# A change to a kernel

A Trainium2 kernel in raw Bass. Each change is traced through the code before it is run; then its result is given, and at the end why.

## The inputs

From the reference program:

~~~python
kernel_name = 'mk_seq_preln_d1_jaxref_r4_f75eec'
_drawn_inputs = setup_inputs
def setup_inputs(seed: int=0):
    np.random.seed(seed)
    _w = jnp.asarray
    def _L0_attn_setup():
        import jax, jax.numpy as jnp
        import numpy as np
        D_IN = 256
        D_OUT = 256
        key = jax.random.key(seed)
        kx, kq, kk, kv = jax.random.split(key, 4)
        x = jax.random.normal(kx, (4, 512, D_IN), dtype=jnp.float32)
        s = 1.0 / np.sqrt(D_IN)
        Wq = jax.random.uniform(kq, (D_IN, D_OUT), jnp.float32, -s, s)
        Wk = jax.random.uniform(kk, (D_IN, D_OUT), jnp.float32, -s, s)
        Wv = jax.random.uniform(kv, (D_IN, D_OUT), jnp.float32, -s, s)
        return {'x': x, 'Wq': Wq, 'Wk': Wk, 'Wv': Wv}
    _L0_attn_in = _L0_attn_setup()
    def _L0_ffn_setup():
        import jax, jax.numpy as jnp
        import numpy as np
        B, S, H = (2, 512, 256)
        E_ROUTED = 8
        TOP_K = 2
        I = 512
        key = jax.random.key(seed)
        ks = jax.random.split(key, 9)
        s = 0.02
        return {'x': jax.random.normal(ks[0], (B, S, H), dtype=jnp.float32), 'shared_gate': jax.random.normal(ks[1], (I, H), dtype=jnp.float32) * s, 'shared_up': jax.random.normal(ks[2], (I, H), dtype=jnp.float32) * s, 'shared_down': jax.random.normal(ks[3], (H, I), dtype=jnp.float32) * s, 'gate_w': jax.random.normal(ks[4], (E_ROUTED, H, I), dtype=jnp.float32) * s, 'up_w': jax.random.normal(ks[5], (E_ROUTED, H, I), dtype=jnp.float32) * s, 'down_w': jax.random.normal(ks[6], (E_ROUTED, I, H), dtype=jnp.float32) * s, 'router_w': jax.random.normal(ks[7], (E_ROUTED, H), dtype=jnp.float32) * s, 'routing_bias': jnp.zeros((E_ROUTED,), dtype=jnp.float32)}
    _L0_ffn_in = _L0_ffn_setup()
    _d = {'L0_attn_x': _L0_attn_in['x'], 'L0_attn_Wq': _L0_attn_in['Wq'], 'L0_attn_Wk': _L0_attn_in['Wk'], 'L0_attn_Wv': _L0_attn_in['Wv'], 'L0_ffn_shared_gate': _L0_ffn_in['shared_gate'], 'L0_ffn_shared_up': _L0_ffn_in['shared_up'], 'L0_ffn_shared_down': _L0_ffn_in['shared_down'], 'L0_ffn_gate_w': _L0_ffn_in['gate_w'], 'L0_ffn_up_w': _L0_ffn_in['up_w'], 'L0_ffn_down_w': _L0_ffn_in['down_w'], 'L0_ffn_router_w': _L0_ffn_in['router_w'], 'L0_ffn_routing_bias': _L0_ffn_in['routing_bias']}
    _x0 = _d['L0_attn_x']
    _d['L0_attn_x'] = jax.random.normal(jax.random.fold_in(jax.random.key(seed), 1), (8, 512, 256), dtype=_x0.dtype)
    del _x0
    return _d
def setup_inputs(seed=0):
    import zlib
    import numpy as np
    out = dict(_drawn_inputs(seed))
    spreads = {'L0_ffn_routing_bias': (0.0, 0.8)}
    factors = {'L0_ffn_gate_w': 3.398,
     'L0_ffn_up_w': 3.355,
     'L0_ffn_down_w': 3.355,
     'L0_ffn_router_w': 3.923,
     'L0_ffn_shared_gate': 2.858,
     'L0_ffn_shared_up': 2.692,
     'L0_ffn_shared_down': 2.703}
    for name, (base, spread) in spreads.items():
        noise = np.random.default_rng([zlib.crc32(name.encode()), seed]).standard_normal(out[name].shape)
        drawn = base * np.exp(spread * noise) if base else spread * noise
        out[name] = jnp.asarray(drawn.astype(out[name].dtype))
    for name, factor in factors.items():
        out[name] = (out[name] * factor).astype(out[name].dtype)
    return out
~~~

## The kernel

This version passes the check below. Parts that the changes do not touch are left out, as marked.

~~~python
from contextlib import ExitStack
import concourse.bass as bass
from concourse import mybir
F32 = mybir.dt.float32
F16 = mybir.dt.float16
BF16 = mybir.dt.bfloat16
I32 = mybir.dt.int32
ALU = mybir.AluOpType
ACT = mybir.ActivationFunctionType
X = mybir.AxisListType.X
ds = bass.ds
P = 128
B, S, D = 8, 512, 256
T = B * S
E, TOPK, I = 8, 2, 512
NB = S // P
KD = D // P
KI = I // P
NP = NB * (NB + 1) // 2
TT = 256
TILES = (TOPK * T - E) // TT + E
EPS = 1e-5
WS = 16.0
NEG = -1e30
MAT = KD * I
WJ = 3 * MAT
CH = WJ // 4
CHUNKS = 4
REG = T + TT
SPARE = E * REG
ROWS = (E + 1) * REG
RW = 2 * D + 2 * (1 + E)
RC = RW // 2
SHARED = T // TT
def wait(eng, sem, value):
    if isinstance(value, int) and value <= 0:
        return
    eng.wait_ge(sem, value)
def gate(eng, sem, value, passed):
    if isinstance(value, int) and value <= 0:
        return
    eng.wait_ge(sem, value)
    eng.sem_inc(passed, 1)
class Chain:
    def __init__(self, eng, sem, per, run):
        self.eng, self.sem, self.per, self.run, self.k = eng, sem, per, run, 0
    def then(self, ins):
        ins.then_inc(self.sem, 1)
        self.k += 1
        assert self.k <= self.per
        return ins
    def last(self):
        self.eng.wait_ge(self.sem, self.run * self.per + self.k)
def build(nc, x, wq_t, wk_t, wv, w_all, router, bias, out):
    with ExitStack() as ctx:
        ctx.enter_context(nc.allow_low_precision(reason="sums of whole numbers below 2^24, written as int32"))
        def sb(name, width, dt):
            return ctx.enter_context(nc.sbuf_tensor(name, [P, width], dt))
        def sem(name):
            return ctx.enter_context(nc.semaphore(name))
        rows = nc.dram_tensor("rows", [ROWS, RC], I32, kind="Internal").ap()
# ... lines 62 to 103 left out
        ix8 = sb("ix8", NB * E, mybir.dt.uint32)
        idxf = sb("idxf", TOPK * NB, F32)
        one_hot = sb("one_hot", TOPK * NB * E, F32)
        wv_ = sb("wv_", NB * E, F32)
        den = sb("den", NB, F32)
# ... lines 109 to 113 left out
        pos = sb("pos", NB * E, F32)
        pm = sb("pm", TOPK * NB * E, F32)
        sidx = sb("sidx", TOPK * NB, I32)
        aux = sb("aux", 2 * 2 * (1 + E), I32)
        start_tab = sb("start_tab", TILES, I32)
# ... lines 119 to 127 left out
        bank = [ctx.enter_context(nc.psum_tensor(f"bank{i}", [P, 512], F32)) for i in range(8)]
        G, U, Y = [bank[0], bank[2]], [bank[1], bank[3]], bank[4]
        PT0, PT1, PT2 = bank[5], bank[6], bank[7]
        T_BANK, V_BANK, S_BANK, PV_BANK = (PT0, PT1), (PT2, U[1]), (G[1], PT0, PT1, PT2), (PT1, PT2)
        LG_BANK, PX_BANK = PT0, PT0
# ... lines 133 to 144 left out
        dump_in = sem("dump_in")
        ln1, ln2 = sem("ln1"), sem("ln2")
        rstd1_rdy, rstd2_rdy = sem("rstd1_rdy"), sem("rstd2_rdy")
        xn_put = sem("xn_put")
        xn2_put = sem("xn2_put")
# ... lines 150 to 164 left out
        x1_put = sem("x1_put")
        lg_mm, lg_read = sem("lg_mm"), sem("lg_read")
        r_exp, r_dve = sem("r_exp"), sem("r_dve")
        px_mm, px_dve = sem("px_mm"), sem("px_dve")
# ... lines 169 to 182 left out
        R_STEPS = 13
        LN1_STEPS, LN2_STEPS = 7, 6
        T_STEPS = 20
        ZERO_ROWS, ROWS_PER = 32, TOPK * NB * 16
        R_MASK = 7
        AW = 2 * (1 + E)
        def at(q):
            return q * (q + 1) // 2
        P32_AT, PHL_AT = (0, P, 4 * P, 0), (0, 8 * P, 2 * P, 8 * P)
        def blk(t3):
            return t3.rearrange("p (n d) -> p n d", n=NB)
        def w_ap(j, part, off, n):
            return w[:, ds(j * (2 * WJ) + (part * WJ + off), n)]
        PASSES = ((0, 0), (0, 1), (1, 0))
        block = ctx.enter_context(nc.Block())
        @block.sync
        def _(sp):
# ... lines 200 to 206 left out
                         wv.rearrange("(k p) d -> p k d", p=P)).then_inc(qk_in, 16)
            sp.dma_start(tt[:, 1024:1024 + 2 * KD * E].bitcast(F32).rearrange("p (k d) -> p k d", k=KD),
                         router.rearrange("(k p) d -> p k d", p=P)).then_inc(small_in, 16)
            sp.dma_start(biases[:, 0:E], bias.partition_broadcast(P)).then_inc(small_in, 16)
            def w_load(chunk, slot):
                gate(sp, w_lo, chunk - 1, sp_past)
                sp.dma_start(wst[:, slot * CH:(slot + 1) * CH],
                             w_all[:, ds(chunk * CH, CH)]).then_inc(w_in[slot], 16)
            w_load(0, 0)
            w_load(1, 1)
            def x_load(b, done):
                sp.dma_start(blk(x1[:, b * NB * D:(b + 1) * NB * D]),
                             x[b * S:(b + 1) * S, :].rearrange("(n p) d -> p n d", p=P)).then_inc(done, 16)
            x_load(1, x_second)
            def xn_transpose(b):
                gate(sp, s_mm, NB * b, sp_past)
                gate(sp, xn_lo, b + 1, sp_past)
                sp.dma_start_transpose(xnt[:, :].rearrange("p (n r) -> p n r", r=P),
                                       xnrow[:, :]).then_inc(xnt_in, 16)
            xn_transpose(0)
            for b in range(2, B):
                x_load(b, x_rest)
            sp.wait_ge(c_dve, 2)
            sp.dma_start(out[T:T + TT, :].rearrange("(a p) d -> p a d", p=P),
                         p32[:, 0:2 * D].rearrange("p (a d) -> p a d", a=2)).then_inc(dump_in, 16)
            for chunk in (2, 3, 4, 5):
                w_load(chunk, chunk % 2)
            def out_base(b):
                gate(sp, y_read, 2 * b + 2, sp_past)
                sp.dma_start(out[ds(b * S, S), :].rearrange("(n p) d -> p n d", p=P),
                             blk(x1[:, ds(b * (NB * D), NB * D)])).then_inc(out_done, 16)
            def xn2_transpose(b, par, last=False):
                if last:
                    sp.wait_ge(s_mm, NB * B)
                else:
                    gate(sp, gu_mm, 4 * b, sp_past)
                dst = xnt if last else xn2t
                for h2 in range(2):
                    gate(sp, xn2_lo, b * 2 + (h2 + 1), sp_past)
                    sp.dma_start_transpose(
                        dst[:, h2 * 8 * P:(h2 + 1) * 8 * P].rearrange("p (n r) -> p n r", r=P),
                        xnrow[:, h2 * 4 * D:(h2 + 1) * 4 * D]).then_inc(xn2t_in, 16)
                sp.dma_start(xrow[par][:, :].rearrange("p (n c) -> p n c", n=NB)[:, :, 0:2 * D],
                             xnrow[:, :].rearrange("p (n c) -> p n c", n=NB)).then_inc(xrow_in, 16)
            def batch(b, par, first=False, final=False):
                if not first:
                    xn2_transpose(b - 1, 1 - par)
                g = b * CHUNKS + CHUNKS + 2
                for q in range(NB):
                    part = slice(2 * P * at(q), 2 * P * at(q + 1))
                    gate(sp, pv_mm, 2 * b, sp_past)
                    gate(sp, p_lo, NB * b + q + 1, sp_past)
                    sp.dma_start_transpose(ptr[:, part].rearrange("p (n r) -> p n r", r=P),
                                           phl[:, PHL_AT[q]:PHL_AT[q] + 2 * P * (q + 1)]).then_inc(pt_in[q], 16)
                w_load(g, 0)
                if not final:
                    xn_transpose(b + 1)
                w_load(g + 1, 1)
                if not final:
                    w_load(g + 2, 0)
                if not final:
                    w_load(g + 3, 1)
                else:
                    xn2_transpose(b, par, last=True)
                if not first:
                    out_base(b - 1)
            batch(0, 0, first=True)
            sp.wait_ge(rows_in, ZERO_ROWS)
            with sp.Fori(1, B - 2, 2) as b:
                for s in range(2):
                    batch(b + s, (1 + s) % 2)
            batch(B - 1, (B - 1) % 2, final=True)
            def load_tile(n, slot, read, used):
                row = sp.value_load(start_tab[0:1, ds(n, 1)], min_val=0, max_val=ROWS - TT)
                gate(sp, gu_mm, read, sp_past)
                sp.dma_start_transpose(
                    xt[:, slot * 4 * TT:(slot + 1) * 4 * TT].rearrange("p (c r) -> p c r", r=TT),
                    rows[ds(row, TT), 0:D].bitcast(F16)).then_inc(xt_in[slot], 16)
                gate(sp, y_out, used, sp_past)
                sp.dma_start(aux[:, slot * AW:(slot + 1) * AW].rearrange("p (a c) -> p a c", a=2),
                             rows[ds(row, TT), D:RC].rearrange("(a p) c -> p a c", p=P)
                             ).then_inc(ax_in[slot], 16)
            sp.wait_ge(tab, T_STEPS)
            sp.wait_ge(rows_in, ZERO_ROWS + B * ROWS_PER)
            load_tile(0, 0, 2 * SHARED - 4, 0)
            load_tile(1, 1, 2 * SHARED - 4, 0)
            out_base(B - 1)
            with sp.Fori(2, TILES - 2, 2) as n:
# ... lines 295 to 299 left out
        def _(pool):
            cc = nc.gpsimd
            steps = [0]
            def const(ins):
                ins.then_inc(c_rdy, 1)
                steps[0] += 1
            def const_wait():
                pool.wait_ge(c_rdy, steps[0])
# ... lines 308 to 330 left out
            const_wait()
            def rstd_of(i, lns, steps, run, rdy):
                pool.wait_ge(lns, run * steps + 6)
                cc.tensor_tensor(rstd[i][:, :], ve[i][:, :], halves[:, :], ALU.pow).then_inc(rdy, 1)
            def xn_low(b):
                pool.wait_ge(xn_hi, b + 1)
                cc.tensor_tensor(xnrow[:, :].rearrange("p (n c) -> p n c", n=NB)[:, :, D:2 * D], blk(xn32[:, :]),
                                 xnrow[:, :].rearrange("p (n c) -> p n c", n=NB)[:, :, 0:D],
                                 ALU.subtract).then_inc(xn_lo, 1)
            def w_low(g, slot, j, c):
                gate(pool, w_hi, g + 1, pool_past)
                cc.tensor_tensor(w[:, ds(j * (2 * WJ) + (WJ + c * CH), CH)], wst[:, slot * CH:(slot + 1) * CH],
                                 w[:, ds(j * (2 * WJ) + c * CH, CH)], ALU.subtract).then_inc(w_lo, 1)
            def put_idx(b, par):
                if par == 0:
                    pool.wait_ge(rows_in, ZERO_ROWS)
                cc.tensor_copy(xrow[par][:, :].bitcast(I32).rearrange("p (n c) -> p n c", n=NB)[:, :, D],
                               tokidx[:, ds(b * NB, NB)]).then_inc(idx_put, 1)
            def scatter(b, par, k):
                gate(pool, sidx_rdy, b + 1, pool_past)
                gate(pool, xrow_in, b * 16 + 16, pool_past)
                gate(pool, idx_put, b + 1, pool_past)
                for n in range(NB):
                    cc.indirect_dma_start(
                        rows, bass.IndirectOffsetOnAxis(ap=sidx[:, k * NB + n:k * NB + n + 1], axis=0),
                        xrow[par][:, n * RW:(n + 1) * RW].bitcast(I32), None).then_inc(rows_in, 16)
            rstd_of(0, ln1, LN1_STEPS, 0, rstd1_rdy)
            pool.wait_ge(c_dve, 1)
            pool.wait_ge(c_pad, 1)
            for a in range(2):
                zero = xrow[0][:, a * RW:(a + 1) * RW].bitcast(I32)
                cc.dma_start(rows.rearrange("(e r) c -> r e c", e=E + 1)[a * P:(a + 1) * P],
                             zero.unsqueeze(1).to_broadcast([P, E + 1, RC])).then_inc(rows_in, 16)
            xn_low(0)
            for c in range(CHUNKS):
                w_low(c, c % 2, 0, c)
            def batch(b, par, first=False, final=False):
                g = b * CHUNKS + CHUNKS
                if not final:
                    rstd_of(0, ln1, LN1_STEPS, b + 1, rstd1_rdy)
                w_low(g, 0, b + 1, 0)
                if not final:
                    xn_low(b + 1)
                w_low(g + 1, 1, b + 1, 1)
                if not first:
                    put_idx(b - 1, 1 - par)
                if final:
                    rstd_of(1, ln2, LN2_STEPS, b, rstd2_rdy)
                if not first:
                    scatter(b - 1, 1 - par, 0)
                if not final:
                    rstd_of(1, ln2, LN2_STEPS, b, rstd2_rdy)
                if not first:
                    scatter(b - 1, 1 - par, 1)
                w_low(g + 2, 0, b + 1, 2)
                w_low(g + 3, 1, b + 1, 3)
            batch(0, 0, first=True)
            with pool.Fori(1, B - 2, 2) as b:
                for s in range(2):
                    batch(b + s, (1 + s) % 2)
            batch(B - 1, (B - 1) % 2, final=True)
            for q in range(NB):
                pool.wait_ge(pt_in[q], 16 * B)
            cc.iota(tio.rearrange("p (t e) -> p t e", t=TILES), pattern=[[1, TILES], [0, E]],
                    base=0, channel_multiplier=0, **imp).then_inc(tio_rdy, 1)
            put_idx(B - 1, (B - 1) % 2)
            for k in range(TOPK):
                scatter(B - 1, (B - 1) % 2, k)
            def y_add(n, slot, cnt):
                gate(pool, y_read, n + (SHARED + 1), pool_past)
                gate(pool, ax_in[slot], cnt, pool_past)
                gate(pool, y_out, n * 32, pool_past)
                for a in range(2):
                    cc.indirect_dma_start(
                        out, bass.IndirectOffsetOnAxis(
                            ap=aux[:, slot * AW + a * (1 + E):slot * AW + a * (1 + E) + 1], axis=0),
                        ysb[:, (slot * 2 + a) * D:(slot * 2 + a + 1) * D], None,
                        compute_op=ALU.add).then_inc(y_out, 16)
            pool.wait_ge(out_done, 16 * B)
            pool.wait_ge(dump_in, 16)
            y_add(0, 0, 16)
            with pool.Fori(1, TILES - 1, 2) as n:
                for s in range(2):
                    y_add(n + s, (1 + s) % 2, n * 8 + (8 + 16 * s))
        @block.scalar
        def _(act):
            a = nc.scalar
            def copy(o, i, scale=1.0):
                return a.activation(o, i, ACT.Copy, scale=scale)
# ... lines 420 to 422 left out
            copy(rw[:, 0:KD * E], tt[:, 1024:1024 + 2 * KD * E].bitcast(F32), WS).then_inc(prep_hi, 1)
            def w_split(g, slot, cnt, j, c):
                piece = wst[:, slot * CH:(slot + 1) * CH]
                act.wait_ge(w_in[slot], cnt)
                copy(piece, piece, WS).then_inc(w_scaled, 1)
                gate(act, w_scaled, g + 1, act_past)
                copy(w[:, ds(j * (2 * WJ) + c * CH, CH)], piece).then_inc(w_hi, 1)
            def xn_normalise(b):
                gate(act, ln1, b * LN1_STEPS + LN1_STEPS, act_past)
                if not (isinstance(b, int) and b < 2):
                    gate(act, xn2_lo, b * 2 - 2, act_past)
                for i in range(NB):
                    ins = a.activation(xn32[:, i * D:(i + 1) * D], x1[:, ds(b * (NB * D) + i * D, D)],
                                       ACT.Identity, scale=rstd[0][:, i:i + 1], bias=nmr[:, i:i + 1])
                ins.then_inc(xn_put, 1)
            def xn_high(b):
                act.wait_ge(xn_put, b + 1)
                if isinstance(b, int) and b < 2:
                    wait(act, xnt_in, 16 * b)
                else:
                    gate(act, xn2t_in, 32 * b - 32, act_past)
                    act.wait_ge(xrow_in, 16 * b - 16)
                copy(xnrow[:, :].rearrange("p (n c) -> p n c", n=NB)[:, :, 0:D], blk(xn32[:, :])).then_inc(xn_hi, 1)
# ... lines 446 to 448 left out
            copy(wm[:, 0:KD * D], PT0[:, :], WS).then_inc(prep_hi, 1)
            for c in range(CHUNKS):
                w_split(c, c % 2, 16 * (c // 2 + 1), 0, c)
            def ffn_half(t, half, inline=False):
                tanh(t, half, inline)
                split_h(t, half, inline)
            def tanh(t, half, inline=False):
                act.wait_ge(gu_mm, t * 2 + half + 1)
                if not inline:
                    act.wait_ge(f_lo, t * 2 - 2 + half + 1)
                a.activation(th[:, half * 512:(half + 1) * 512], G[half][:, :], ACT.Tanh,
                             scale=0.5 / WS).then_inc(f_tanh, 1)
            def split_h(t, half, inline=False):
                act.wait_ge(f_h, t * 2 + half + 1)
                if not inline:
                    act.wait_ge(dn_mm, t * 2 - 2 + half + 1)
                copy(h[:, half * 512:(half + 1) * 512], th[:, half * 512:(half + 1) * 512]).then_inc(f_hi, 1)
            def xn2_high(b, par, h2):
                act.wait_ge(xn2_put, NB * b + 2 * h2 + 2)
                copy(xnrow[:, :].rearrange("p (n c) -> p n c", n=NB)[:, 2 * h2:2 * h2 + 2, 0:D],
                     blk(xn32[:, :])[:, 2 * h2:2 * h2 + 2]).then_inc(xn2_hi, 1)
            def batch(b, par, first=False, final=False):
                for m in range(KD):
                    act.wait_ge(t_mm, KD * b + m + 1)
                    if first:
                        act.wait_ge(prep_lo, 3)
                    wait(act, s_mm, NB * b)
                    copy(tt[:, m * S:(m + 1) * S], T_BANK[m][:, :]).then_inc(t_hi, 1)
                for m in range(2):
                    if not first:
                        xn2_high(b - 1, 1 - par, m)
                    act.wait_ge(v_mm, 2 * b + m + 1)
                    wait(act, pv_mm, 2 * b)
                    copy(v[:, m * S:(m + 1) * S], V_BANK[m][:, :]).then_inc(v_hi, 1)
                for q in range(NB):
                    n = (q + 1) * P
                    sbank = S_BANK[q]
                    act.wait_ge(s_nm, NB * b + q + 1)
                    if q == 0:
                        wait(act, x1_put, NB * b)
                        if first:
                            act.wait_ge(dump_in, 16)
                    if q == 3:
                        act.wait_ge(p_lo, NB * b + 2)
                    a.activation(p32[:, P32_AT[q]:P32_AT[q] + n], sbank[:, 0:n], ACT.Exp,
                                 bias=nm[:, q:q + 1], scale=1.0 / (16.0 * WS),
                                 accum_out=sums[:, q:q + 1]).then_inc(s_exp, 1)
                    act.wait_ge(s_exp, NB * b + q + 1)
                    if q == 3:
                        act.wait_ge(pt_in[1], 16 * b + 16)
                    else:
                        wait(act, pt_in[3 if q == 1 else q], 16 * b)
                    copy(phl[:, PHL_AT[q]:PHL_AT[q] + n], p32[:, P32_AT[q]:P32_AT[q] + n]).then_inc(p_hi, 1)
                if not first:
                    act.wait_ge(lg_read, b)
                    a.activation(ez[:, :], z[:, :], ACT.Exp, scale=-1.0).then_inc(r_exp, 1)
                    tanh(2 * b - 2, 0, inline=True)
                w_split(b * CHUNKS + CHUNKS, 0, 32 * b + 48, b + 1, 0)
                if not first:
                    split_h(2 * b - 2, 0, inline=True)
                    tanh(2 * b - 2, 1, inline=True)
                if not final:
                    xn_normalise(b + 1)
                if not first:
                    split_h(2 * b - 2, 1, inline=True)
                if not final:
                    xn_high(b + 1)
                if not first and not final:
                    tanh(2 * b - 1, 0)
                w_split(b * CHUNKS + (CHUNKS + 1), 1, 32 * b + 48, b + 1, 1)
                if not first and not final:
                    tanh(2 * b - 1, 1)
                    split_h(2 * b - 1, 0)
                    split_h(2 * b - 1, 1)
                w_split(b * CHUNKS + (CHUNKS + 2), 0, 32 * b + 64, b + 1, 2)
                w_split(b * CHUNKS + (CHUNKS + 3), 1, 32 * b + 64, b + 1, 3)
            batch(0, 0, first=True)
            with act.Fori(1, B - 2, 2) as b:
                for s in range(2):
                    batch(b + s, (1 + s) % 2)
            batch(B - 1, (B - 1) % 2, final=True)
            ffn_half(SHARED - 3, 0)
            for h2 in range(2):
                xn2_high(B - 1, (B - 1) % 2, h2)
            ffn_half(SHARED - 3, 1)
            act.wait_ge(lg_read, B)
            a.activation(ez[:, :], z[:, :], ACT.Exp, scale=-1.0).then_inc(r_exp, 1)
            for t in (SHARED - 2, SHARED - 1):
                for half in range(2):
                    ffn_half(t, half)
            def y_copy(n, slot, cnt, free):
                j = act.value_load(w_tab[0:1, ds(n, 1)], min_val=0, max_val=E)
                gate(act, ax_in[slot], cnt, act_past)
                gate(act, y_out, free, act_past)
                gate(act, dn_mm, n * 2 + (2 * SHARED + 2), act_past)
                for c in range(2):
                    ins = a.activation(ysb[:, (slot * 2 + c) * D:(slot * 2 + c + 1) * D], Y[:, c * D:(c + 1) * D],
                                       ACT.Copy, scale=aux[:, :].bitcast(F32)[
                                           :, ds(j + (slot * AW + c * (1 + E)), 1)])
                ins.then_inc(y_read, 1)
            def tile(n, before=None):
                ffn_half(n + SHARED, 0)
                if before is not None:
                    y_copy(n - 1, *before)
                ffn_half(n + SHARED, 1)
# ... lines 554 to 562 left out
        def _(dve):
# ... lines 564 to 568 left out
            def low(o, full, hi, scale=None):
                if scale is None:
                    return d.tensor_tensor(o, full, hi, ALU.subtract)
                return d.scalar_tensor_tensor(out=o, in0=full, scalar=scale, in1=hi, op0=ALU.mult, op1=ALU.subtract)
            def stats_of(i, lns, steps, run, src, chain=None):
                c = Chain(dve, lns, steps, run)
                for n in range(NB):
                    ins = d.bn_stats(stats[:, 6 * n:6 * n + 6], src(n))
                c.then(ins)
                aggregate(i, c)
                return c
            def aggregate(i, c):
                gate(dve, c.sem, c.run * c.per + 1, dve_past)
                for n in range(NB):
                    c.then(d.bn_aggr(mv[i][:, 2 * n:2 * n + 2], stats[:, 6 * n:6 * n + 6]))
                c.last()
                c.then(d.tensor_scalar(ve[i][:, :], mv[i][:, :].rearrange("p (n c) -> p n c", c=2)[:, :, 1],
                                       EPS, None, ALU.add))
            def shift_of(run, c):
                dve.wait_ge(rstd1_rdy, run + 1)
                c.then(d.scalar_tensor_tensor(out=nmr[:, :], in0=mv[0][:, :].rearrange("p (n c) -> p n c", c=2)[:, :, 0],
                                              scalar=-1.0, in1=rstd[0][:, :], op0=ALU.mult, op1=ALU.mult))
            def x_of(b):
                return lambda i: x1[:, ds(b * (NB * D) + i * D, D)]
# ... lines 593 to 607 left out
            def read_logits(r):
                dve.wait_ge(lg_mm, r + 1)
                d.scalar_tensor_tensor(out=z[:, :], in0=LG_BANK[:, 0:NB * E], scalar=1.0 / WS, in1=biases[:, :],
                                       op0=ALU.mult, op1=ALU.add).then_inc(lg_read, 1)
# ... lines 612 to 625 left out
            def one_hots(r, c):
                c.then(d.tensor_copy(idxf[:, :].rearrange("p (k n) -> p k n", k=TOPK),
                                     ix8[:, :].rearrange("p (n e) -> p e n", e=E)[:, 0:TOPK, :])); c.last()
                c.then(d.tensor_tensor(b3(one_hot), eidx[:, :].unsqueeze(1).to_broadcast([P, TOPK * NB, E]),
                                       idxf[:, :].unsqueeze(2).to_broadcast([P, TOPK * NB, E]), ALU.is_equal)); c.last()
                c.then(d.tensor_tensor(mask[:, :], one_hot[:, 0:NB * E], one_hot[:, NB * E:2 * NB * E], ALU.add))
                assert c.k == R_MASK
            def weights(r, par, c):
                mxk = mx8[:, :].rearrange("p (n e) -> p e n", e=E)
                c.last()
                c.then(d.tensor_tensor(den[:, :], mxk[:, 0, :], mxk[:, 1, :], ALU.add))
                c.then(d.tensor_tensor(wv_[:, :], pr[:, :], mask[:, :], ALU.mult)); c.last()
                c.then(d.reciprocal(rden[:, :], den[:, :]))
                c.then(d.tensor_reduce(msum[:, :], mask[:, :].rearrange("p (n e) -> p e n", n=NB), X, ALU.add)); c.last()
                if par == 0:
                    dve.wait_ge(rows_in, ZERO_ROWS)
                c.then(d.scalar_tensor_tensor(
                    out=xrow[par][:, :].bitcast(F32).rearrange("p (n c) -> p n c", n=NB)[:, :, D + 1:RC],
                    in0=b3(wv_), scalar=1.0 / WS, in1=rden[:, :].unsqueeze(2).to_broadcast([P, NB, E]),
                    op0=ALU.mult, op1=ALU.mult))
                c.then(d.tensor_tensor(cum[:, :], cum[:, :], msum[:, :], ALU.add)); c.last()
                assert c.k == c.per, c.k
            def places(r):
                dve.wait_ge(px_mm, r + 1)
                d.tensor_tensor(pos[:, :], PX_BANK[:, 0:NB * E], base[:, :], ALU.add).then_inc(px_dve, 1)
                d.tensor_copy(cumh[:, :], cum[:, :]).then_inc(px_dve, 1)
                dve.wait_ge(px_dve, r * 3 + 2)
                d.tensor_tensor(pm[:, :].rearrange("p (k m) -> p k m", k=TOPK),
                                pos[:, :].unsqueeze(1).to_broadcast([P, TOPK, NB * E]),
                                one_hot[:, :].rearrange("p (k m) -> p k m", k=TOPK), ALU.mult).then_inc(px_dve, 1)
                dve.wait_ge(px_dve, r * 3 + 3)
                dve.wait_ge(rows_in, ROWS_PER * r + ZERO_ROWS)
                d.tensor_reduce(sidx[:, :], b3(pm), X, ALU.add).then_inc(sidx_rdy, 1)
            def ffn_half(t, half):
                g, u = G[half], U[half]
                tb = th[:, half * 512:(half + 1) * 512]
                dve.wait_ge(f_tanh, t * 2 + half + 1)
                d.scalar_tensor_tensor(out=tb, in0=tb, scalar=1.0, in1=g[:, :], op0=ALU.add,
                                       op1=ALU.mult).then_inc(f_sg, 1)
                dve.wait_ge(f_sg, t * 2 + half + 1)
                d.scalar_tensor_tensor(out=tb, in0=tb, scalar=0.5 / (WS * WS), in1=u[:, :], op0=ALU.mult,
                                       op1=ALU.mult).then_inc(f_h, 1)
            def ffn_low(t, half):
                tb = th[:, half * 512:(half + 1) * 512]
                dve.wait_ge(f_hi, t * 2 + half + 1)
                low(h[:, (2 + half) * 512:(3 + half) * 512], tb, h[:, half * 512:(half + 1) * 512]).then_inc(f_lo, 1)
            def add_shared(t, blk0):
                dve.wait_ge(dn_mm, t * 2 + 2)
                o = x1[:, ds(blk0 * D, 2 * D)]
                d.scalar_tensor_tensor(out=o, in0=Y[:, :], scalar=1.0 / WS, in1=o, op0=ALU.mult,
                                       op1=ALU.add).then_inc(y_read, 1)
            def ln2_put(b, h2):
                if h2 == 0:
                    dve.wait_ge(xn_lo, b + 2 if not isinstance(b, int) or b < B - 1 else B)
                    dve.wait_ge(rstd2_rdy, b + 1)
                for i in (2 * h2, 2 * h2 + 1):
                    d.tensor_scalar(xn32[:, i * D:(i + 1) * D], x_of(b)(i), mv[1][:, 2 * i:2 * i + 1],
                                    rstd[1][:, i:i + 1], ALU.subtract, ALU.mult).then_inc(xn2_put, 1)
            def ln2_low(b, par, h2):
                dve.wait_ge(xn2_hi, 2 * b + h2 + 1)
                r0 = xnrow[:, :].rearrange("p (n c) -> p n c", n=NB)[:, 2 * h2:2 * h2 + 2]
                low(r0[:, :, D:2 * D], blk(xn32[:, :])[:, 2 * h2:2 * h2 + 2], r0[:, :, 0:D]).then_inc(xn2_lo, 1)
            def batch(b, par, first=False, final=False):
                if not first:
                    ln2_put(b - 1, 0)
                for m in range(KD):
                    dve.wait_ge(t_hi, KD * b + m + 1)
                    low(tt[:, (KD + m) * S:(KD + m + 1) * S], T_BANK[m][:, :],
                        tt[:, m * S:(m + 1) * S]).then_inc(t_lo, 1)
                if not first:
                    ln2_put(b - 1, 1)
                for m in range(2):
                    if not first:
                        ln2_low(b - 1, 1 - par, m)
                    dve.wait_ge(v_hi, 2 * b + m + 1)
                    low(v[:, (2 + m) * S:(3 + m) * S], V_BANK[m][:, :],
                        v[:, m * S:(m + 1) * S]).then_inc(v_lo, 1)
                if not final:
                    c1 = stats_of(0, ln1, LN1_STEPS, b + 1, x_of(b + 1))
                def p_low(q):
                    n = (q + 1) * P
                    dve.wait_ge(p_hi, NB * b + q + 1)
                    low(phl[:, PHL_AT[q] + n:PHL_AT[q] + 2 * n], p32[:, P32_AT[q]:P32_AT[q] + n],
                        phl[:, PHL_AT[q]:PHL_AT[q] + n]).then_inc(p_lo, 1)
                for q in range(NB):
                    n = (q + 1) * P
                    dve.wait_ge(s_mm, NB * b + q + 1)
                    if q == 0:
                        wait(dve, s_exp, NB * b)
                    d.tensor_reduce(mx[:, q:q + 1], S_BANK[q][:, 0:n], X, ALU.max).then_inc(s_max, 1)
                    dve.wait_ge(s_max, NB * b + q + 1)
                    d.tensor_scalar(nm[:, q:q + 1], mx[:, q:q + 1], -1.0 / (16.0 * WS), None,
                                    ALU.mult).then_inc(s_nm, 1)
                    if q:
                        p_low(q - 1)
                    if q == 1 and not final:
                        shift_of(b + 1, c1)
                if not first:
                    read_logits(b - 1)
                p_low(NB - 1)
                if not first:
                    ta, tb = 2 * b - 2, 2 * b - 1
                    ffn_half(ta, 0)
                    chain = route(b - 1)
                    ffn_low(ta, 0)
                    ffn_half(ta, 1)
                    one_hots(b - 1, chain)
                    ffn_low(ta, 1)
                    weights(b - 1, 1 - par, chain)
                    if not final:
                        ffn_half(tb, 0)
                    else:
                        places(b - 1)
                        add_shared(ta, b * NB - NB)
                dve.wait_ge(s_exp, NB * b + NB)
                d.tensor_scalar(s16[:, :], sums[:, :], WS, None, ALU.mult).then_inc(sum_dve, 1)
                dve.wait_ge(sum_dve, 2 * b + 1)
                d.reciprocal(rs[:, :], s16[:, :]).then_inc(sum_dve, 1)
                if not first and not final:
                    ffn_half(tb, 1)
                    places(b - 1)
                c2 = Chain(dve, ln2, LN2_STEPS, b)
                dve.wait_ge(sum_dve, 2 * b + 2)
                for h2 in range(2):
                    dve.wait_ge(pv_mm, 2 * b + h2 + 1)
                    for q in (2 * h2, 2 * h2 + 1):
                        o = x1[:, ds(b * (NB * D) + q * D, D)]
                        d.scalar_tensor_tensor(out=o, in0=PV_BANK[h2][:, (q % 2) * D:(q % 2 + 1) * D],
                                               scalar=rs[:, q:q + 1], in1=o, op0=ALU.mult,
                                               op1=ALU.add).then_inc(x1_put, 1)
                    gate(dve, x1_put, NB * b + 2 * h2 + 2, dve_past)
                    for q in (2 * h2, 2 * h2 + 1):
                        ins = d.bn_stats(stats[:, 6 * q:6 * q + 6], x_of(b)(q))
                    if h2 == 1 and not first and not final:
                        ffn_low(tb, 0)
                c2.then(ins)
                aggregate(1, c2)
                if not first and not final:
                    add_shared(ta, b * NB - NB)
                    ffn_low(tb, 1)
                if not first:
                    if not final:
                        add_shared(tb, b * NB - (NB - 2))
            batch(0, 0, first=True)
            dve.wait_ge(x_rest, (B - 2) * 16)
            with dve.Fori(1, B - 2, 2) as b:
                for s in range(2):
                    batch(b + s, (1 + s) % 2)
            batch(B - 1, (B - 1) % 2, final=True)
            ffn_half(SHARED - 3, 0)
            for h2 in range(2):
                ln2_put(B - 1, h2)
            ffn_low(SHARED - 3, 0)
            for h2 in range(2):
                ln2_low(B - 1, (B - 1) % 2, h2)
            ffn_half(SHARED - 3, 1)
            ffn_low(SHARED - 3, 1)
            read_logits(B - 1)
            chain = route(B - 1)
            one_hots(B - 1, chain)
            add_shared(SHARED - 3, T // P - NB - 2)
            ffn_half(SHARED - 2, 0)
            weights(B - 1, (B - 1) % 2, chain)
            places(B - 1)
            ffn_low(SHARED - 2, 0)
            ffn_half(SHARED - 2, 1)
            ffn_low(SHARED - 2, 1)
            c = Chain(dve, tab, T_STEPS, 0)
            r_ = lambda i: tf[0:1, i * E:(i + 1) * E]
            CNT, CF, INC, PREV, VAL, TMP, ONE = (r_(i) for i in range(7))
            t3 = lambda t_: t_[0:1, :].rearrange("p (t e) -> p t e", e=E)
            per_tile = lambda t_: t_.unsqueeze(1).to_broadcast([1, TILES, E])
            t1 = lambda i: p32[0:1, i * TILES:(i + 1) * TILES]
            dve.wait_ge(tio_rdy, 1)
            dve.wait_ge(cnt_mm, 1)
            c.then(d.tensor_copy(CNT, PT2[0:1, 0:E])); c.last()
            c.then(d.tensor_scalar(ti[0:1, :], CNT, float(TT - 1), None, ALU.add)); c.last()
            c.then(d.tensor_single_scalar(ti[0:1, :], ti[0:1, :], TT.bit_length() - 1, ALU.logical_shift_right)); c.last()
            c.then(d.tensor_copy(CF, ti[0:1, :])); c.last()
            c.then(d.memset(ONE, 1.0)); c.last()
            c.then(d.tensor_tensor_scan(INC, ONE, CF, 0.0, ALU.mult, ALU.add)); c.last()
            c.then(d.tensor_tensor(PREV, INC, CF, ALU.subtract)); c.last()
            c.then(d.scalar_tensor_tensor(out=TMP, in0=PREV, scalar=float(TT), in1=CNT, op0=ALU.mult,
                                          op1=ALU.add)); c.last()
            c.then(d.tensor_tensor(VAL, TMP, erow[0:1, 0:E], ALU.add)); c.last()
            c.then(d.tensor_tensor(t3(oh), t3(tio), per_tile(PREV), ALU.is_ge)); c.last()
            c.then(d.tensor_tensor(t3(ot), t3(tio), per_tile(INC), ALU.is_lt)); c.last()
            c.then(d.tensor_tensor(oh[0:1, :], oh[0:1, :], ot[0:1, :], ALU.mult)); c.last()
            c.then(d.tensor_tensor(t3(ot), t3(oh), per_tile(erow[0:1, E:2 * E]), ALU.mult)); c.last()
            c.then(d.tensor_reduce(w_tab[0:1, :], t3(ot), X, ALU.add)); c.last()
# ... lines 816 to 821 left out
            ffn_half(SHARED - 1, 0)
            add_shared(SHARED - 2, T // P - 4)
            ffn_low(SHARED - 1, 0)
            ffn_half(SHARED - 1, 1)
            ffn_low(SHARED - 1, 1)
            def tile(n, shared_before=False):
                t = n + SHARED
                ffn_half(t, 0)
                if shared_before:
                    add_shared(SHARED - 1, T // P - 2)
                ffn_low(t, 0)
                ffn_half(t, 1)
                ffn_low(t, 1)
            tile(0, True)
            with dve.Fori(1, TILES) as n:
                tile(n)
        @block.tensor
        def _(pe):
# ... lines 840 to 880 left out
            def logits(r, last=False):
                pe.wait_ge(xn2t_in, r * 32 + 32)
                src = xn4 if last else xn24
                for i in range(NB):
                    cnt = 0
                    for k in range(KD):
                        for xs, ws in PASSES:
                            ins = mm(LG_BANK[:, i * E:(i + 1) * E], src[:, i, xs * KD + k, :],
                                     rw[:, (ws * KD + k) * E:(ws * KD + k + 1) * E],
                                     start=(cnt == 0), stop=(cnt == 3 * KD - 1))
                            cnt += 1
                ins.then_inc(lg_mm, 1)
            def prefix(r):
                pe.wait_ge(r_dve, r * R_STEPS + R_MASK)
                mm(PX_BANK[:, 0:NB * E], tri[:, :], mask[:, :], start=True, stop=False)
                for i in range(NB - 1):
                    n = NB - 1 - i
                    mm(PX_BANK[:, (i + 1) * E:NB * E].rearrange("p (n e) -> p n e", e=E), ones[:, :],
                       mask[:, i * E:(i + 1) * E].unsqueeze(1).to_broadcast([P, n, E]),
                       start=False, stop=False)
                mm(PX_BANK[:, 0:NB * E].rearrange("p (n e) -> p n e", e=E), ones[:, :],
                   cumh[:, :].unsqueeze(1).to_broadcast([P, NB, E]), start=False, stop=True).then_inc(px_mm, 1)
# ... lines 903 to 917 left out
            def half_batch(src4, i):
                return lambda c: src4[:, 2 * i:2 * i + 2, c, :]
            def batch(b, first=False, final=False):
                pe.wait_ge(xnt_in, b * 16 + 16)
                wait(pe, x1_put, NB * b - 2)
# ... lines 923 to 959 left out
                if not first:
                    pe.wait_ge(s_exp, NB * b + 2)
                    logits(b - 1)
                    pe.wait_ge(w_lo, CHUNKS)
                    ta, tb = 2 * b - 2, 2 * b - 1
                    gate_up(ta, 0, 0, half_batch(xn24, 0), True, covered=True)
                    pe.wait_ge(v_lo, 2 * b + 2)
                    pe.wait_ge(s_exp, NB * b + 1)
                    gate_up(ta, 1, 0, half_batch(xn24, 0), True, covered=True)
                    if not final:
                        gate_up(tb, 0, 0, half_batch(xn24, 1), True)
                        gate_up(tb, 1, 0, half_batch(xn24, 1), True)
                    else:
                        down(ta, 0, covered=True)
                    prefix(b - 1)
                pe.wait_ge(v_lo, 2 * b + 2)
                pe.wait_ge(s_exp, NB * b + 4)
                pv(b)
                if not first:
                    if final:
                        gate_up(tb, 0, 0, half_batch(xn24, 1), True)
                        gate_up(tb, 1, 0, half_batch(xn24, 1), True)
                    else:
                        down(ta, 0, covered=True)
                    down(tb, 0)
            batch(0, first=True)
            with pe.Fori(1, B - 1) as b:
                batch(b)
            batch(B - 1, final=True)
            pe.wait_ge(x1_put, NB * B)
            logits(B - 1, last=True)
            ta, tb = SHARED - 2, SHARED - 1
            gate_up(ta, 0, 0, half_batch(xn4, 0), True)
            prefix(B - 1)
            gate_up(ta, 1, 0, half_batch(xn4, 0), True)
            pe.wait_ge(px_dve, 3 * B)
            mm(PT2[:, 0:E], ones[:, :], cumh[:, :], start=True, stop=True).then_inc(cnt_mm, 1)
            gate_up(tb, 0, 0, half_batch(xn4, 1), True)
            down(ta, 0)
            gate_up(tb, 1, 0, half_batch(xn4, 1), True)
            def tile_w(n):
                return pe.value_load(w_tab[0:1, ds(n, 1)], min_val=0, max_val=E)
            def tile(n, slot, cnt, j, j_before):
                t = n + SHARED
                moving = lambda c: xt[:, (slot * 4 + c) * TT:(slot * 4 + c + 1) * TT]
                pe.wait_ge(xt_in[slot], cnt)
                gate_up(t, 0, j, moving, False)
                down(t - 1, j_before)
                gate_up(t, 1, j, moving, False)
            pe.wait_ge(tab, T_STEPS)
            pe.wait_ge(w_lo, (E + 1) * CHUNKS)
            tile(0, 0, 16, tile_w(0), 0)
            with pe.Fori(1, TILES - 1, 2) as n:
# ... lines 1013 to 1016 left out
def kernel(**inputs):
# ... lines 1018 to 1022 left out
    def up(a):
        return a.reshape(KD, P, I).transpose(1, 0, 2).reshape(P, KD * I)
    def down(a):
        return a.reshape(KI, P, D).transpose(1, 0, 2).reshape(P, KI * D)
# ... lines 1027 to 1038 left out
    aps = {n: nc.dram_tensor(n, a.shape, F32, kind="ExternalInput").ap() for n, a in arrays.items()}
    out = nc.dram_tensor("out", (T + TT, D), F32, kind="ExternalOutput").ap()
# ... lines 1041 to 1044 left out
~~~

## The check

Each version is built for the chip and then run in the instruction-level simulator with its race detector on. The run must end, and the outputs must be finite and agree with the reference within bounds. A version can fail by a data race, a semaphore race, a deadlock, NaN or inf, wrong values, a read of memory that it has not written, or a refusal by the build. The simulator fills memory that was never written with NaN and refuses most reads of bytes that still belong to an earlier tile.

## Change 1, to the kernel above

~~~diff
--- before.py
+++ after.py
@@ -229,7 +229,7 @@
             sp.wait_ge(c_dve, 2)
             sp.dma_start(out[T:T + TT, :].rearrange("(a p) d -> p a d", p=P),
                          p32[:, 0:2 * D].rearrange("p (a d) -> p a d", a=2)).then_inc(dump_in, 16)
-            for chunk in (2, 3, 4, 5):
+            for chunk in (2, 3):
                 w_load(chunk, chunk % 2)
             def out_base(b):
                 gate(sp, y_read, 2 * b + 2, sp_past)
@@ -251,7 +251,7 @@
             def batch(b, par, first=False, final=False):
                 if not first:
                     xn2_transpose(b - 1, 1 - par)
-                g = b * CHUNKS + CHUNKS + 2
+                g = b * CHUNKS + CHUNKS
                 for q in range(NB):
                     part = slice(2 * P * at(q), 2 * P * at(q + 1))
                     gate(sp, pv_mm, 2 * b, sp_past)
@@ -259,14 +259,12 @@
                     sp.dma_start_transpose(ptr[:, part].rearrange("p (n r) -> p n r", r=P),
                                            phl[:, PHL_AT[q]:PHL_AT[q] + 2 * P * (q + 1)]).then_inc(pt_in[q], 16)
                 w_load(g, 0)
+                w_load(g + 1, 1)
                 if not final:
                     xn_transpose(b + 1)
-                w_load(g + 1, 1)
-                if not final:
-                    w_load(g + 2, 0)
-                if not final:
-                    w_load(g + 3, 1)
-                else:
+                w_load(g + 2, 0)
+                w_load(g + 3, 1)
+                if final:
                     xn2_transpose(b, par, last=True)
                 if not first:
                     out_base(b - 1)
@@ -368,27 +366,26 @@
                 g = b * CHUNKS + CHUNKS
                 if not final:
                     rstd_of(0, ln1, LN1_STEPS, b + 1, rstd1_rdy)
-                w_low(g, 0, b + 1, 0)
+                if not first:
+                    w_low(g - 2, 0, b, 2)
+                    w_low(g - 1, 1, b, 3)
                 if not final:
                     xn_low(b + 1)
+                w_low(g, 0, b + 1, 0)
                 w_low(g + 1, 1, b + 1, 1)
                 if not first:
                     put_idx(b - 1, 1 - par)
-                if final:
-                    rstd_of(1, ln2, LN2_STEPS, b, rstd2_rdy)
+                rstd_of(1, ln2, LN2_STEPS, b, rstd2_rdy)
                 if not first:
-                    scatter(b - 1, 1 - par, 0)
-                if not final:
-                    rstd_of(1, ln2, LN2_STEPS, b, rstd2_rdy)
-                if not first:
-                    scatter(b - 1, 1 - par, 1)
-                w_low(g + 2, 0, b + 1, 2)
-                w_low(g + 3, 1, b + 1, 3)
+                    for k in range(TOPK):
+                        scatter(b - 1, 1 - par, k)
             batch(0, 0, first=True)
             with pool.Fori(1, B - 2, 2) as b:
                 for s in range(2):
                     batch(b + s, (1 + s) % 2)
             batch(B - 1, (B - 1) % 2, final=True)
+            w_low(E * CHUNKS + 2, 0, E, 2)
+            w_low(E * CHUNKS + 3, 1, E, 3)
             for q in range(NB):
                 pool.wait_ge(pt_in[q], 16 * B)
             cc.iota(tio.rearrange("p (t e) -> p t e", t=TILES), pattern=[[1, TILES], [0, E]],
@@ -503,8 +500,6 @@
                     act.wait_ge(lg_read, b)
                     a.activation(ez[:, :], z[:, :], ACT.Exp, scale=-1.0).then_inc(r_exp, 1)
                     tanh(2 * b - 2, 0, inline=True)
-                w_split(b * CHUNKS + CHUNKS, 0, 32 * b + 48, b + 1, 0)
-                if not first:
                     split_h(2 * b - 2, 0, inline=True)
                     tanh(2 * b - 2, 1, inline=True)
                 if not final:
@@ -513,6 +508,7 @@
                     split_h(2 * b - 2, 1, inline=True)
                 if not final:
                     xn_high(b + 1)
+                w_split(b * CHUNKS + CHUNKS, 0, 32 * b + 48, b + 1, 0)
                 if not first and not final:
                     tanh(2 * b - 1, 0)
                 w_split(b * CHUNKS + (CHUNKS + 1), 1, 32 * b + 48, b + 1, 1)
@@ -686,14 +682,10 @@
                 r0 = xnrow[:, :].rearrange("p (n c) -> p n c", n=NB)[:, 2 * h2:2 * h2 + 2]
                 low(r0[:, :, D:2 * D], blk(xn32[:, :])[:, 2 * h2:2 * h2 + 2], r0[:, :, 0:D]).then_inc(xn2_lo, 1)
             def batch(b, par, first=False, final=False):
-                if not first:
-                    ln2_put(b - 1, 0)
                 for m in range(KD):
                     dve.wait_ge(t_hi, KD * b + m + 1)
                     low(tt[:, (KD + m) * S:(KD + m + 1) * S], T_BANK[m][:, :],
                         tt[:, m * S:(m + 1) * S]).then_inc(t_lo, 1)
-                if not first:
-                    ln2_put(b - 1, 1)
                 for m in range(2):
                     if not first:
                         ln2_low(b - 1, 1 - par, m)
@@ -743,7 +735,6 @@
                 d.reciprocal(rs[:, :], s16[:, :]).then_inc(sum_dve, 1)
                 if not first and not final:
                     ffn_half(tb, 1)
-                    places(b - 1)
                 c2 = Chain(dve, ln2, LN2_STEPS, b)
                 dve.wait_ge(sum_dve, 2 * b + 2)
                 for h2 in range(2):
@@ -756,15 +747,18 @@
                     gate(dve, x1_put, NB * b + 2 * h2 + 2, dve_past)
                     for q in (2 * h2, 2 * h2 + 1):
                         ins = d.bn_stats(stats[:, 6 * q:6 * q + 6], x_of(b)(q))
-                    if h2 == 1 and not first and not final:
-                        ffn_low(tb, 0)
                 c2.then(ins)
+                if not first and not final:
+                    add_shared(ta, b * NB - NB)
                 aggregate(1, c2)
                 if not first and not final:
-                    add_shared(ta, b * NB - NB)
+                    ffn_low(tb, 0)
                     ffn_low(tb, 1)
-                if not first:
-                    if not final:
+                    places(b - 1)
+                if not final:
+                    for h2 in range(2):
+                        ln2_put(b, h2)
+                    if not first:
                         add_shared(tb, b * NB - (NB - 2))
             batch(0, 0, first=True)
             dve.wait_ge(x_rest, (B - 2) * 16)
~~~

### Trace

1. The hunks in order.
- SP prologue: stages weight chunks 2,3 instead of 2..5 (`wst`, `w_in`).
- SP `batch`: `g` is lower by 2, the four `w_load` calls are unconditional, and two precede `xn_transpose(b + 1)`.
- Pool `batch`: chunks g-2, g-1 lead, `xn_low` precedes `w_low(g)`, one `rstd_of(1, ...)` comes before both scatters, and two `w_low` calls follow the last batch.
- ACT `batch`: `w_split(g)` moves behind `xn_high(b + 1)`.
- DVE `batch`: `ln2_put` leaves the start. `places(b - 1)` leaves its slot before the x1 update. `ffn_low(tb, 0)` moves later and `add_shared(ta, ...)` earlier. The end becomes `ffn_low` twice, `places`, `ln2_put(b, ·)`, `add_shared(tb)`. This touches `xn32`, `x1`, `h`, bank 5 (PX_BANK), and `x1_put`, `f_lo`, `px_dve`, `sidx_rdy`.

2. Weight chunk counts. Does each chunk arrive once, with the right count? The prologue loads 0..3. Batch b loads 4b+4..4b+7, so batch 7 ends at 35. ACT waits `32 * b + 48` for chunk 4b+4, the (2b+3)th on slot 0, and 16*(2b+3) agrees. Pool takes 0..3 in two places. `for c in range(CHUNKS)` lies before the batches and handles all four.

3. Step 2 leaves pool's batch indices: batch 1 has g=8 and runs 6,7, then 8,9. Batch 0 runs 4,5. Batch 7 runs 30,31,32,33, and the tail adds 34,35. The increments are 4+2+28+2=36, equal to PE's `(E + 1) * CHUNKS`. Target `j=b`, c=2,3 for g-2,g-1 matches ACT's split one batch earlier.

4. Can the chunk order lock? `w_load(g)` needs `w_lo` 4b+3, thus chunk 4b+2, which opens pool batch b (prologue for b=0). `w_load(g + 1)` needs chunk 4b+3, same place. Their splits end ACT batch b-1, before ACT needs anything of batch b. `xn_transpose(b + 1)` needs `xn_low(b + 1)`, now ahead of `w_low(g)`, and `xn_high` is now ahead of `w_split(g)`. `w_load(g + 2)` needs chunk g and `w_load(g + 3)` chunk g+1, both in the same pool batch ahead of `rstd_of(1, ...)`. ACT's split of g+1 follows `tanh(2 * b - 1, 0)`, whose `f_lo` value is that of `ffn_low(ta, 0)`, early in DVE. No cycle in the printed lines.

5. Does the merged `rstd_of(1, ln2, ...)` lock with scatter? It needs `aggregate(1, c2)`, which on DVE precedes `places(b - 1)`. The scatter then needs `sidx_rdy` b from `places`. `places(b - 1)` needs rows_in `ROWS_PER * (b-1) + 32`, scatters up to b-2, issued in pool batch b-1. `ln2_put(b, 0)` needs `rstd2_rdy` b+1, incremented before the scatters, and `xn_lo` b+2 from `xn_low(b + 1)`. In the last batch `places(B - 2)` is early and needs scatters only through 5, from pool batch 6. Closed.

6. `xn32`: the moved `ln2_put(b)` overwrites it. Its earlier reader, `xn_low(b + 1)`, is waited by `xn_lo` b+2, and that reader itself waits `xn_hi`. The next writer `xn_normalise(b + 2)` gates `xn2_lo` at 2(b+2)-2, both halves of `ln2_low(b)`. The x1 values it reads were waited by `gate(dve, x1_put, NB * b + 2 * h2 + 2, ...)`. `xn2_high(b)` writes `xnrow` only after `t_mm` of batch b+1, which follows `xnt_in`, so the transpose has read it. Batches 0..6 put themselves, batch 7 in the tail: eight in all.

7. `xrow` reuse: `weights(b - 1)` writes the buffer that scatter(b-3) read. `places(b - 2)` waited for those rows one DVE batch earlier, so that remains. `put_idx(b - 1)` follows pool's own wait on `sidx_rdy` b-1, which passes through the same `places`.

8. The moved reads of PSUM. `places(r)` reads `PX_BANK`, that is `PT0`, bank 5: `d.tensor_tensor(pos[:, :], PX_BANK[:, 0:NB * E], base[:, :], ALU.add)`. `T_BANK` is `(PT0, PT1)`, so the next PE batch's first projection half writes bank 5. What keeps that write behind the read? The printed start of PE `batch` is `pe.wait_ge(xnt_in, b * 16 + 16)` and `wait(pe, x1_put, NB * b - 2)`. Before the change, `places(b - 1)` preceded the x1 updates on DVE, so `x1_put` implied that bank 5 had been read.

9. Trip by hand, DVE batch 2, then PE batch 3. `prefix(1)` fills bank 5 and bumps `px_mm` to 2. DVE performs four x1 updates, taking `x1_put` to 12, then add_shared(2), aggregate, `ffn_low(3, 0)`, `ffn_low(3, 1)`, and only then `places(1)`. PE finishes with `down(3, 0)` and enters batch 3: `x1_put` needs 10, met two updates before the last. `xnt_in` 64 comes from `xn_transpose(3)` in SP batch 2, needing `xn_lo` 4, whose chain (`ln1`, `rstd1_rdy`, `xn_put`, `xn_hi`) does not contain `places(1)`.

10. Could `down(3, 0)` close it? Its body is left out. The data it needs is `h` of tile 3, ending in `f_lo` 8 from `ffn_low(3, 1)`, and Y freed by `add_shared(ta)`. Both now precede `places(1)` on DVE. Formerly `ffn_low(tb, 1)` came after it and also protected the bank. DVE program order after `places` reaches PE through `xn2_put`, `xn2_lo`, `xn2t_in`, but that is waited in `logits(2)`, after the projection. `t_lo` of batch 3 needs `t_mm`, also after the write. PE's `px_dve` wait in print is only the tail's `pe.wait_ge(px_dve, 3 * B)`.

11. The matmuls of the projection, with whatever waits stand between, are left out. In the printed lines nothing orders TensorE's write to bank 5 after VectorE's read. The Trainium skill's PSUM page states that engines meeting in one bank and quadrant collide without arbitration, so an actual overlap is an error, too. `down(tb, 0)` probably gives DVE time, so values may survive, but the accesses remain unordered.

12. Remaining: `prefix(b)` reads `cumh` after `r_dve` of the next route, which follows `places` on DVE. `one_hots` of the next batch is later on the same engine too. `ffn_low(tb, 0)` moved later still precedes `down(tb)`. ACT's `split_h` waits `dn_mm` and `f_h`, not the moved items. No new operand or allocation appears.

13. Weighing: weight counts, xn32 and the slots hold, and no deadlock follows. The likely first fault is bank 5, read by the late `places(b - 1)` while the next batch's projection may write it, first possible as DVE batch 1 ends and PE batch 2 begins. A left-out PE wait on `px_dve` could still close it. The forecast is a data race.

Verdict before the run: it fails with a data race (chance of passing: 30 in 100).

### Result

The version failed with a data race.

~~~text
PsumBankConflict: PSUM bank conflict (core 0): PE WRITE(bank5) and the earlier DVE READ(bank5) both use PSUM bank 5, partitions 0-31, and nothing orders them: the earlier instruction is DVE instruction #142 and engine PE is only synchronized with DVE instructions through #141.
Prior Instruction I-2303 : DVE TensorTensor wait:S[px_mm]>=R[DVE_DVE___fori_2024_i_snap_2027] out=[dt.float32@pos_set:[[32, 128], [1, 32]]] in=[dt.float32@bank5_set:[[512, 128], [1, 32]], dt.float32@base_set:[[32, 128], [1, 32]]] op=AluOpType.add  update:S[px_dve]++1
Current Instruction I-3033 :  PE Matmult wait:S[x1_put]>=R[PE_tmp_3030] out=[dt.float32@bank5_set:[[512, 128], [1, 512]]] in=[dt.float16@xnt_set:[[2048, 128], [512, 4], [1, 128]], dt.float16@wm_set:[[1024, 128], [1, 128]]] start_tensor_calc=True stop_tensor_calc=False tile_size=(128, 128) tile_position=(0, 0) 
~~~

## Trying a fix

Steps 8 and 9 found it: I-2303 is the `pos` add in `places(b - 1)` (DVE #142), and I-3033 is the `T_BANK[0]` projection, which waits only on `x1_put` and so covers DVE through #141. `places(b - 1)` must again precede the x1 updates.

~~~diff
--- before.py
+++ after.py
@@ -736,4 +736,5 @@
                 if not first and not final:
                     ffn_half(tb, 1)
+                    places(b - 1)
                 c2 = Chain(dve, ln2, LN2_STEPS, b)
                 dve.wait_ge(sum_dve, 2 * b + 2)
@@ -755,5 +756,4 @@
                     ffn_low(tb, 0)
                     ffn_low(tb, 1)
-                    places(b - 1)
                 if not final:
                     for h2 in range(2):
~~~

The bank 5 read again comes before the `x1_put` increments that PE waits for. No count changes. The earlier `rows_in` wait needs only scatters through b-2, issued in Pool batch b-1 after an `rstd_of` whose aggregate is already past, so no cycle appears. The moved `ln2_put`, weight chunks and merged `rstd_of` stay. The remaining risk is a second race, among left-out waits or aliases, that the first fault hid. Chance of passing: 84 in 100.

The patched version passed the check.

The pass confirms the bank 5 order in the simulator; the patched version was not run on a chip. The patch cures the fault and gives up the late `places(b - 1)`. "waits only on `x1_put`" omits `xnt_in`; #141, just before the read, is `ffn_low(tb, 1)`, behind every x1 update, so its cover likely comes from left-out waits. "must again precede" is too strong: a PE wait on `px_dve` would also order the pair.

## Why change 1 failed

Two engines in one bank and quadrant at the same time collide without arbitration, by the Trainium skill's PSUM page, so the bank's next writer has to wait for the read itself or for something ordered after it. Before the change the x1 updates and `ffn_low(tb, 1)` both followed `places(b - 1)` on DVE, and protected it. A chip would be harmed if the two accesses overlap in time, with an error or wrong data (not run).

The trace in hindsight. The forecast was right. Steps 8 to 10 decided it, and the hand trip in step 9 holds.

Step 2 has a false sentence: "Pool takes 0..3 in two places." The printed pool code takes them in one place, the loop `for c in range(CHUNKS)` before the batches, as the step's next sentence says. The sum in step 3, "4+2+28+2=36", is right: it counts batches 1 to 7 as 28. The slip does not touch the forecast.

Steps 10 and 11 rested on the left-out body of `down` and the left-out projection matmuls. The result settles that doubt: no hidden PE wait orders the pair. Step 5's finding that the merged `rstd_of` does not lock was made with `places(b - 1)` late. The patched version keeps the merge with `places(b - 1)` early, and passes.

To carry over. When a PSUM read moves later on its engine, check which increments the bank's next writer on another engine waits on, and whether at least one of them is still made by the read itself or by something ordered after it.
